# A change to a kernel

A Trainium2 kernel in raw Bass. Each change is traced through the code before it is run; then its result is given, and at the end why.

## The inputs

The reference program's inputs, by name, type and shape:

~~~text
x: float32 [8, 512, 512]
ctx_2048: float32 [8, 64, 512]
mask_BxS2_ik0: int32 [8, 64]
g_xattn: float32 [1]
g_ffn: float32 [1]
L0_xattn_Wq: float32 [512, 512]
L0_xattn_bq: float32 [512]
L0_xattn_Wk: float32 [512, 512]
L0_xattn_bk: float32 [512]
L0_xattn_Wv: float32 [512, 512]
L0_xattn_bv: float32 [512]
L0_xattn_Wo: float32 [512, 512]
L0_xattn_bo: float32 [512]
L0_xattn_ln_gamma: float32 [512]
L0_xattn_ln_beta: float32 [512]
L0_xattn_residual_scale: float32 []
L0_ffn_gate_w: float32 [2048, 512]
L0_ffn_gate_b: float32 [2048]
L0_ffn_val_w: float32 [2048, 512]
L0_ffn_val_b: float32 [2048]
L0_ffn_out_w: float32 [512, 2048]
L0_ffn_out_b: float32 [512]
~~~

## The kernel

This version passes the check below. Parts that the changes do not touch are left out, as marked.

~~~python
import math
from contextlib import ExitStack
import concourse.bass as bass
from concourse import mybir
F32 = mybir.dt.float32
F16 = mybir.dt.float16
BF16 = mybir.dt.bfloat16
I32 = mybir.dt.int32
ALU = mybir.AluOpType
ACT = mybir.ActivationFunctionType
AX = mybir.AxisListType.X
P = 128
# ... lines 13 to 19 left out
HALF = 1536.0
# ... lines 21 to 26 left out
ROUND = 12582912.0 + 0x6600
class Signal:
    def __init__(self, sem, per, first=0):
        self.sem, self.per, self.first = sem, per, first
    def count(self, row, n):
        return (row - self.first) * self.per + n
def build(nc, x, ctx_in, mask, g_x, g_f, Wq, bq, Wk, bk, Wv, bv, Wo, bo, ln_g, ln_b, res_scale,
          gate_w, gate_b, val_w, val_b, out_w, out_b, out):
    B, S, D = x.shape
    T = ctx_in.shape[1]
    F = gate_w.shape[0]
    NH = 16
    HD = D // NH
    KC = D // P
    FC = F // P
    NT = S // P
    CW = 512
    NCH = F // CW
# ... lines 45 to 50 left out
    with es:
        es.enter_context(nc.allow_non_contiguous_dma(reason="small tables"))
        def sb(name, shape, dt=F32):
            return es.enter_context(nc.sbuf_tensor(name, shape, dt))
        def sem(name):
            return es.enter_context(nc.semaphore(name))
        def per_row(name, per, first=0):
            return Signal(sem(name), per, first)
        k_dram = nc.dram_tensor("k_scratch", [P, 2 * KC, B, T], F16, kind="Internal").ap()
        bias_dram = nc.dram_tensor("bias_scratch", [PARTS, 2, F], BF16, kind="Internal").ap()
        v_dram = nc.dram_tensor("v_scratch", [BT, D], F32, kind="Internal").ap()
        ternary = sb("ternary", [P, 3 * KC * F], F16)
# ... lines 63 to 74 left out
        k_cut = area(3).bitcast(F16).rearrange("p (two n) -> p two n", two=2)
# ... lines 76 to 81 left out
        q_parts = room(6).bitcast(F16).rearrange("p (j s) -> p j s", j=NPAIR)
        def high_low(n):
            both = room(n).bitcast(F16).rearrange("p (two k s) -> p two k s", two=2, k=KC)
# ... lines 85 to 87 left out
        cT_both, hT_both = (room(n).bitcast(F16).rearrange("p (k s) -> p k s", k=2 * KC) for n in (7, 8))
# ... lines 89 to 91 left out
        xq32 = room(11)[:, 0:D]
        c_tok = room(11)[:, 2 * D:].rearrange("p (t d) -> p t d", t=2)
        q_whole = c_tok
        hidT = [r.bitcast(F16).rearrange("p (k n) -> p k n", k=FC) for r in (room(2)[:, 0:2 * D], room(3)[:, 2 * D:])]
        hid16 = room(2)[:, 2 * D:].bitcast(F16)
# ... lines 97 to 104 left out
        wq_hi, wq_lo, wo_hi, wo_lo = (sb(n, [P, KC, D], F16) for n in ("wq_hi", "wq_lo", "wo_hi", "wo_lo"))
# ... lines 106 to 109 left out
        unused_abs = valb_b[:, :].bitcast(F16)
        x0 = [xa[:, 0, :], xa[:, 1, :], room(4)[:, 0:D], room(4)[:, D:2 * D]]
        row_max_at = sb("row_max", [1, 5])
        unused_abs_out_w = room(4)[:, 0:2 * D].bitcast(F16)
# ... lines 114 to 126 left out
        kcur = sb("kcur", [P, 2 * NPAIR, 2 * T], F16)
        vcur = sb("vcur", [P, NPAIR, 2 * HD + 2])
        den_inv = sb("den_inv", [P, NT, NH])
        delta = sb("delta", [P, D])
# ... lines 131 to 136 stand in the diff
        ones = sb("ones", [P, P])
        bq_c = sb("bq_c", [P, KC])
# ... lines 139 to 163 left out
        round_c = sb("round_c", [P, 3])
# ... lines 165 to 173 left out
        xscale = sb("xscale", [P, NT])
# ... lines 175 to 180 left out
        psum = es.enter_context(nc.psum_tensor("psum", [P, 8 * CW], F32))
        bank = [psum[:, i * CW:(i + 1) * CW] for i in range(8)]
        psG, psV, psA = bank[0:2], bank[2:4], bank[4:6]
        psT, psO = bank[6], bank[7]
        psPV = psum[:, 4 * CW:6 * CW].rearrange("p (j n) -> p j n", j=NPAIR)
        psPV_first = [psum[:, i * CW:(i + 2) * CW].rearrange("p (j n) -> p j n", j=NPAIR) for i in (0, 2)]
        def half(b):
            return b[:, :].bitcast(F16)
        row_bank, all_max = psT[0:1, P:2 * P], psT[:, 0:5]
        def first_c_bank(t):
            return psA[1] if t % 2 else psT
        def low(ap):
            return ap.bitcast(F16).rearrange("p (n two) -> p n two", two=2)[:, :, 0]
# ... lines 194 to 225 left out
        s_met_sp, s_met_dve, s_met_pool = (sem(f"{e}_waits_met") for e in ("sync", "vector", "pool"))
# ... lines 227 to 273 left out
        xs_ready = per_row("x_scales", NT)
        iv_ready = per_row("inverse_scales", NT)
        iv_part = per_row("inverse_scale_part", NT * PARTS)
# ... lines 277 to 284 stand in the diff
        vb_ready = per_row("val_biased", NT * BIASED_BY_VECTOR)
        hid_ready = per_row("hidden_ready", NT * NCH)
# ... lines 287 to 295 left out
        iT_ready = per_row("inverse_rows_ready", NT)
# ... lines 297 to 303 left out
        def wait(eng, signal, row, n):
            value = signal.count(row, n)
            if isinstance(value, int) and value <= 0:
                return
            eng.wait_ge(signal.sem, value)
        def wait_alone(eng, met, signal, row, n):
            wait(eng, signal, row, n)
            eng.sem_inc(met, 1)
# ... lines 312 to 325 left out
        def ahead(row, t, n):
            return row + (t + n) // NT, (t + n) % NT
# ... lines 328 to 336 left out
        SETUP_BANKS = 4
        IN_TURN = [(name, k) for name in ("wk", "wv", "ctx", "keys", "values", "wq", "wo") for k in range(KC)]
# ... lines 339 to 344 left out
        def _(sp):
# ... lines 346 to 354 left out
            def normed_x(row, t):
                last, u = ahead(row, t, -2)
                wait_alone(sp, s_met_sp, lo_ready, last, u + 1)
                sp.dma_start(xa[:, t % 2, :], x[row, t * P:(t + 1) * P, :]).then_inc(xa_loaded[t % 2].sem, 16)
            def load_keys(row):
                if row is not FIRST + 1:
                    wait_alone(sp, s_met_sp, sc_done, row - 1, NPAIR)
# ... lines 362 to 368 left out
            def residual_x(row, t):
                last, u = ahead(row, t, -2)
                wait_alone(sp, s_met_sp, x1_ready, last, u + 1)
                sp.dma_start(xres[:, t % 2, :], x[row, t * P:(t + 1) * P, :]).then_inc(xt_loaded[t % 2].sem, 16)
            def hidden_T(row, t):
                last, u = ahead(row, t, -2)
                wait_alone(sp, s_met_sp, o_done, last, u + 1)
                for h in range(2):
                    wait_alone(sp, s_met_sp, h16_ready, row, 2 * t + h + 1)
                    sp.dma_start_transpose(hidT[t % 2][:, h * FC // 2:(h + 1) * FC // 2, :],
                                           hid16[:, h * F // 2:(h + 1) * F // 2]).then_inc(hidT_loaded.sem, 16)
            def h_T(row, t):
                if t == 0:
# ... lines 382 to 387 stand in the diff
                wait_alone(sp, s_met_sp, cl_ready, row, t + 1)
                sp.dma_start_transpose(cT_both[:, :, t * P:(t + 1) * P], both16[t % 2]).then_inc(cT_loaded[t % 2].sem, 16)
# ... lines 390 to 396 left out
            def body(b, prev, ffn, att, pre):
                a, c = b + 1, b + 2
                if b is FIRST:
# ... lines 400 to 407 left out
                    normed_x(1, 3)
                    sp.wait_ge(s_wtr, 4)
# ... lines 410 to 415 stand in the diff
                    h_T(1, 3)
                    for t in range(2):
# ... lines 418 to 423 left out
                for t in range(NT):
                    if pre and t == 0 and (prev or not ffn):
                        for u in range(2):
                            normed_x(c, u)
                    if t < 2 and ffn:
                        residual_x(b, t + 2)
                    if t >= 2 and att:
                        residual_x(a, t - 2)
                    if t == 0 and att:
# ... lines 433 to 436 left out
                        wait_alone(sp, s_met_sp, pv_done, a - 1, NT)
# ... lines 438 to 441 left out
                    if prev if t == 0 else ffn:
                        hidden_T(*ahead(b, t, -1))
                    if pre and t in (1, 2):
# ... lines 445 to 455 stand in the diff
                wait_alone(sp, s_met_sp, y_ready, b, t + 1)
# ... lines 457 to 516 left out
        def _(pool):
# ... lines 518 to 524 left out
            G.tensor_copy(eye16[:], eye[:]).then_inc(s_eye, 1)
# ... lines 526 to 544 left out
            def update_start(row, t):
                if row is FIRST + 1 and t == 0:
                    pool.wait_ge(s_tanh, 2)
                wait(pool, xt_loaded[t % 2], row, 16 * (t // 2 + 1))
                G.tensor_tensor(xres[:, t % 2, :], xres[:, t % 2, :], beta_b[:], ALU.add).then_inc(xres_ready.sem, 1)
# ... lines 550 to 556 stand in the diff
                whole, left = inv[:, 0, :], inv[:, 1, :]
                parts = inv_cols[:, t % 2, 0:2 * PARTS * PARTS].rearrange("p (g i j) -> p g i j", g=2, j=PARTS)
# ... lines 559 to 569 left out
            def update_resid(row, t):
# ... lines 571 to 573 left out
                G.tensor_tensor(resid[:, t, :], x1, outb_b[:], ALU.add).then_inc(res_ready.sem, 1)
            def result(row, t):
                wait(pool, ys_ready, row, t + 1)
                G.tensor_tensor(resid[:, t, :], resid[:, t, :], y_part[:, t % 2, :], ALU.add).then_inc(y_ready.sem, 1)
# ... lines 578 to 585 left out
            def body(b, prev, ffn, att, pre):
# ... lines 587 to 602 left out
                if att:
# ... lines 604 to 606 left out
                for t in range(NT):
                    update = att if t == NT - 1 else ffn
                    if update:
                        update_start(*ahead(b, t, 1))
                    if pre:
                        ln1_root(c, t)
                    if prev if t < 2 else ffn:
                        result(*ahead(b, t, -2))
                    attend = att and t == 2
                    if attend:
                        c_low(a, 0)
                    if pre and t == 3:
                        h_low(c, 2)
                    if update:
                        root(*ahead(b, t, 1), 1)
                    if attend:
                        c_low(a, 1)
                    if update:
                        update_inverse(*ahead(b, t, 1))
                    if attend:
                        c_low(a, 2)
                    if update:
                        update_resid(*ahead(b, t, 1))
                    if attend:
                        c_low(a, 3)
                    if pre and t != 2:
# ... lines 633 to 660 left out
        def _(act):
            A = nc.scalar
            def sum_abs(n, c):
# ... lines 664 to 666 left out
                A.activation(unused_abs_out_w if n == 2 else unused_abs, raw_w[n][c], ACT.Abs,
                             accum_out=wsum[:, n, c:c + 1]).then_inc(s_wabs, 1)
            def round_w(n, c):
                act.wait_ge(s_wrec, n + 1)
                A.activation(raw_w[n][c], raw_w[n][c], ACT.Identity, scale=wrec[:, n:n + 1],
                             bias=round_c[:, 0:1]).then_inc(s_wround, 1)
            def weight_copy(n, g):
                act.wait_ge(s_wtr, W_GROUPS * n + g + 1)
                A.activation(weight_T(n, g), half(gate_val_w_bank(n, g)).rearrange("p (k n) -> p k n", k=2), ACT.Identity,
                             bias=round_c[:, 1:2]).then_inc(s_wcopy, 1)
            def norm(row, t):
                wait(act, sh1, row, t + 1)
                tile = x0[t] if row is FIRST + 1 else xa[:, t % 2, :]
                A.activation(tile, tile, ACT.Identity, scale=rstd[:, 0, t:t + 1],
                             bias=shift1[:, t:t + 1]).then_inc(h_ready.sem, 1)
            def first_h_high(t):
                act.wait_ge(s_h0_tr, t + 1)
                A.copy(hT_hi[:, :, t * P:(t + 1) * P],
                       psA[t % 2].rearrange("p (k n) -> p k n", k=KC)).then_inc(s_h0_hi, 1)
            def h_high(row, t):
# ... lines 687 to 695 left out
                A.copy(both16[t % 2][:, 0:D], xa[:, t % 2, :]).then_inc(hi_ready.sem, 1)
            def body(b, prev, ffn, att, pre):
                a, c = b + 1, b + 2
                def silu(t, n):
                    if ffn and not prev and (t, n) == (1, 0):
                        act.wait_ge(s_wtr, 2 * W_GROUPS + 2)
                    wait(act, g_done, b, NCH * t + n + 1)
                    A.activation(gs[:, t % 2, n * CW:(n + 1) * CW], psG[n % 2], ACT.Silu,
                                 scale=dequant[:, t, 0:1]).then_inc(silu_done.sem, 1)
                def quant(row, t):
                    wait(act, hs_ready, row, t + 1)
                    for h in range(2):
# ... lines 708 to 721 stand in the diff
                    older, u = ahead(row, t, -2)
                    wait(act, y_ready, older, u + 1)
                    A.activation(y_part[:, t % 2, :], psO, ACT.Identity,
                                 scale=oscale[:, t:t + 1]).then_inc(ys_ready.sem, 1)
                def hidden_codes(row, t, h):
                    cols = slice(h * F // 2, (h + 1) * F // 2)
                    if h == 0:
                        last, u = ahead(row, t, -1)
                        wait(act, hidT_loaded, last, 16 * 2 * (u + 1))
                    if ffn and not prev and (t, h) == (0, 0):
                        act.wait_ge(s_wtr, 2 * W_GROUPS + 4)
                    wait(act, hq_ready, row, 2 * t + h + 1)
                    A.activation(hid16[:, cols], gs[:, t % 2, cols], ACT.Identity,
                                 bias=round_c[:, 2:3]).then_inc(h16_ready.sem, 1)
                def query(m):
# ... lines 737 to 747 left out
                    A.activation(whole, psA[(m + 1) % 2][:], ACT.Identity, scale=down_q[:, 0:1],
                                 bias=bq_c[:, m:m + 1]).then_inc(qT_ready.sem, 1)
                    wait(act, qT_ready, a, m + 1)
                    A.copy(q_parts[0:P // 2, 2 * m, :], whole[0:P // 2, :])
                    A.copy(q_parts[P // 2:, 2 * m + 1, :], whole[P // 2:, :]).then_inc(qh_ready.sem, 1)
                def exps(js):
                    for j in js:
# ... lines 755 to 757 left out
                        A.activation(probs[:, j, :], psA[(j + 1) % 2][:], ACT.Exp, scale=scur[:, 0:1],
                                     bias=scur[:, 1:2]).then_inc(p_ready.sem, 1)
                def c_high(t):
                    if b is FIRST:
                        act.wait_ge(s_c0_tr, t + 1)
                        A.copy(cT_hi[:, :, t * P:(t + 1) * P],
# ... lines 764 to 767 left out
                    elif pre:
# ... lines 769 to 772 left out
                    A.copy(both16[t % 2][:, 0:D], c_tok[:, t % 2, :]).then_inc(ch_ready.sem, 1)
                def first_row():
# ... lines 775 to 791 left out
                    c_high(2)
                    c_high(3)
# ... lines 794 to 800 stand in the diff
                    h_high(1, 2)
                    h_high(1, 3)
# ... lines 803 to 820 left out
                for t in range(NT):
                    last = ahead(b, t, -1)
                    down = prev if t == 0 else ffn
# ... lines 824 to 839 stand in the diff
                            round_w(2, n - 1)
                        if ffn and not prev and (t, n) == (1, 0):
                            round_w(2, W_CHUNKS - 1)
                        if att and t == 2 and n:
                            c_high(n - 1)
                        if down and n in (CODES_AT, CODES_AT + 1):
                            hidden_codes(*last, n - CODES_AT)
                        if pre and n == 1:
                            norm(c, t)
# ... lines 849 to 860 stand in the diff
                        inverse_rows(*ahead(b, t, 1))
                    if att and t == 2:
                        c_high(NT - 1)
                    if ffn and not prev and t == 0:
                        round_w(2, 2)
                    result_first = attend or not att
                    end = ffn and not att and t == NT - 1
                    if ffn and not result_first:
                        quant(b, t)
                    if down and not end:
                        result(*last)
                    if ffn and result_first and not end:
                        quant(b, t)
            def copy(name, k, dst):
                act.wait_ge(s_pe, TURN[name, k] + 1)
                A.copy(dst[:, k, :], turn_bank(name, k)).then_inc(s_free_act, 1)
            def high(name, n, k, hi):
                act.wait_ge(s_up, n + 1)
                act.wait_ge(s_pe, TURN[name, k] + 1)
                A.activation(hi[:, k, :], turn_bank(name, k), ACT.Identity, scale=up[:, n:n + 1]).then_inc(s_hi, 1)
            def keys(m):
                act.wait_ge(s_pe, TURN["keys", m] + 1)
                A.activation(kv_raw[:, (m // 2 + 1) % 2, m % 2 * D:(m % 2 + 1) * D], turn_bank("keys", m),
                             ACT.Identity, bias=bk_c[:, m:m + 1]).then_inc(s_kraw, 1)
# ... lines 885 to 906 left out
            A.activation(tanh_x[:], gates[:, 0:1], ACT.Tanh)
            A.activation(tanh_f[:], gates[:, 1:2], ACT.Tanh).then_inc(s_tanh, 1)
            def values(r):
                act.wait_ge(s_pe, TURN["values", r] + 1)
                A.copy(v_raw[r // 2][:, r % 2 * D:(r % 2 + 1) * D], turn_bank("values", r)).then_inc(s_free_act, 1)
# ... lines 912 to 917 left out
            A.activation(gamma_b[:], gamma_b[:], ACT.Identity, scale=tanh_x[:, 0:1])
            A.activation(beta_b[:], beta_b[:], ACT.Identity, scale=tanh_x[:, 0:1])
            A.activation(outb_b[:], outb_b[:], ACT.Identity, scale=tanh_f[:, 0:1]).then_inc(s_tanh, 1)
            act.wait_ge(s_up, 4)
            A.activation(k_cut[:, 0, :], kT_all, ACT.Identity, scale=up[:, 3:4]).then_inc(s_khi, 1)
# ... lines 923 to 930 left out
            for q in (2, 3):
                cols = slice(q * QUARTER, (q + 1) * QUARTER)
                A.activation(last_hidden[:, cols], last_hidden[:, cols], ACT.Identity, scale=hscale[:, NT - 1:NT],
                             bias=round_c[:, 0:1]).then_inc(s_end_q[1], 1)
            for q in (2, 3):
                act.wait_ge(s_end_tr[1], q - 1)
                A.activation(hidT[(NT - 1) % 2][:, q * KC:(q + 1) * KC, :].rearrange("p k n -> p (k n)"),
                             half(bank[q])[:, 0:QUARTER], ACT.Identity,
                             bias=round_c[:, 1:2]).then_inc(s_end_T[1], 1)
        @block.vector
        def _(dve):
# ... lines 942 to 952 left out
            def weight_sum(n):
                dve.wait_ge(s_wabs, W_CHUNKS * (n + 1))
                V.tensor_reduce(wsum1[:, n:n + 1], wsum[:, n, :], AX, ALU.add).then_inc(s_wsum, 1)
# ... lines 956 to 969 left out
            def weight_clip(n, c):
                dve.wait_ge(s_wround, sum(g <= (n, c) for g in ROUNDED_BY_SCALAR))
                V.tensor_scalar(raw_w[n][c], raw_w[n][c], ROUND + 1.0, ROUND - 1.0, ALU.min,
                                ALU.max).then_inc(s_wclip, 1)
            def weight_copy(n, g):
# ... lines 975 to 978 left out
                src = half(out_w_bank(g) if n == 2 else gate_val_w_bank(n, g))
# ... lines 980 to 985 left out
                V.tensor_scalar(dst, src, -HALF, None, ALU.add).then_inc(s_wcopy_v, 1)
# ... lines 987 to 996 left out
            def x_stats_var(row, t):
                wait(dve, ag1, row, t + 1)
                V.tensor_scalar(var_e[:, 0, t:t + 1], mv[:, t, 0, 1:2], EPS, None, ALU.add).then_inc(ve1.sem, 1)
# ... lines 1000 to 1019 left out
            def body(b, prev, ffn, att, pre):
                a, c = b + 1, b + 2
                def hidden(t, n):
                    part = gs[:, t % 2, n * CW:(n + 1) * CW]
                    wait(dve, v_done, b, NCH * t + n + 1)
                    if n < BIASED_BY_VECTOR:
                        if not prev and (t, n) == (0, 0):
                            dve.wait_ge(s_vbias, 16)
                        V.scalar_tensor_tensor(out=psV[n % 2], in0=psV[n % 2], scalar=dequant[:, t, 1:2],
                                               in1=valb_b[:, n * CW:(n + 1) * CW],
                                               op0=ALU.mult, op1=ALU.add).then_inc(vb_ready.sem, 1)
                        wait(dve, vb_ready, b, BIASED_BY_VECTOR * t + n + 1)
                        wait(dve, silu_done, b, NCH * t + n + 1)
                        V.tensor_tensor(part, psV[n % 2], part, ALU.mult).then_inc(hid_ready.sem, 1)
                        return
                    wait(dve, silu_done, b, NCH * t + n + 1)
                    V.scalar_tensor_tensor(out=part, in0=psV[n % 2], scalar=dequant[:, t, 1:2], in1=part,
                                           op0=ALU.mult, op1=ALU.mult).then_inc(hid_ready.sem, 1)
                def hidden_max(t, h):
                    wait(dve, hid_ready, b, NCH * t + 2 * h + 2)
                    V.tensor_reduce(hmax[:, t, h:h + 1], gs[:, t % 2, h * F // 2:(h + 1) * F // 2], AX, ALU.max,
                                    apply_absolute_value=True).then_inc(hm_ready.sem, 1)
                def hidden_scale(t):
# ... lines 1043 to 1045 left out
                    wait(dve, hg_ready, b, t + 1)
                    V.reciprocal(hr[:, t:t + 1], hg[:, t:t + 1]).then_inc(hr_ready.sem, 1)
# ... lines 1048 to 1057 stand in the diff
                        wait(dve, wo_done, row, t + 1)
                        V.bn_stats(stats[:, t, 1, :], psA[0]).then_inc(ln_stat.sem, 1)
                    pre_last = pre and update and tx >= 2
                    pre = pre and not pre_last
                    if pre:
                        x_stats_start(c, tx)
                    if update:
                        wait_alone(dve, s_met_dve, ln_stat, row, n)
                        V.bn_aggr(mv[:, t, 1, :], stats[:, t, 1, :]).then_inc(ln_ag.sem, 1)
                    if pre:
                        x_stats_mean(c, tx)
                    if update:
                        wait(dve, ln_ag, row, n)
                        V.tensor_scalar(var_e[:, 1, t:t + 1], mv[:, t, 1, 1:2], rs_down2[:, 0:1], EPS, ALU.mult,
                                        ALU.add).then_inc(ln_ve.sem, 1)
                    if pre:
                        x_stats_var(c, tx)
                    if update:
                        last, u = ahead(row, t, -1)
                        wait(dve, res_ready, last, u + 1)
# ... lines 1078 to 1081 left out
                def new_x(row, t):
# ... lines 1083 to 1085 left out
                    V.scalar_tensor_tensor(out=x1, in0=delta[:], scalar=rstd[:, 1, t:t + 1], in1=xres[:, t % 2, :],
                                           op0=ALU.mult, op1=ALU.add).then_inc(x1_ready.sem, 1)
                def x1_stats(row, t):
# ... lines 1089 to 1094 left out
                    V.tensor_scalar(var_e[:, 2, t:t + 1], mv[:, t, 2, 1:2], EPS, None, ALU.add).then_inc(ln_ve.sem, 1)
                def input_scale(row, t):
                    last, u = ahead(row, t, -1)
                    wait(dve, xq_ready, last, u + 1)
                    V.tensor_scalar(x1c, x1, mv[:, t, 2, 0:1], None, ALU.subtract).then_inc(xc_ready.sem, 1)
                    wait(dve, xc_ready, row, t + 1)
                    V.tensor_reduce(xmax[:, t:t + 1], x1c, AX, ALU.max,
# ... lines 1102 to 1108 left out
                    if b is not FIRST:
                        V.tensor_scalar(dequant[:, t, :], deq[:, 0:2], xg[:, t:t + 1], None, ALU.mult)
# ... lines 1111 to 1116 stand in the diff
                    V.tensor_scalar(both, both, EXP_HI, EXP_LO, ALU.min, ALU.max).then_inc(p_clip.sem, 1)
                def attention_out(t):
# ... lines 1119 to 1122 left out
                    last, u = ahead(a, t, -2)
# ... lines 1124 to 1127 left out
                    else:
                        wait(dve, cl_ready, last, u + 1)
# ... lines 1130 to 1139 left out
                def first_row():
# ... lines 1141 to 1162 left out
                    new_x(0, 0)
                    x1_stats(0, 0)
# ... lines 1165 to 1170 stand in the diff
                    V.tensor_scalar(dequant[:, 0, :], deq[:, 0:2], xg[:, 0:1], None, ALU.mult).then_inc(s_const, 1)
                    x_stats(1, 3)
                    weight_copy(0, 1)
                    weight_copy(0, 3)
# ... lines 1175 to 1181 stand in the diff
                    weight_copy(0, 7)
                    weight_clip(1, 1)
# ... lines 1184 to 1189 left out
                out_w_now = ffn and not prev
                for t in range(NT):
                    nxt, last = ahead(b, t, 1), ahead(b, t, -1)
                    update = att if t == NT - 1 else ffn
                    down = prev if t == 0 else ffn
                    if ffn and t == NT - 1:
# ... lines 1196 to 1198 left out
                    else:
                        statistics(update, pre, *nxt, t)
                    for n in range(NCH):
# ... lines 1202 to 1204 left out
                        if ffn and (t < NT - 1 or n):
# ... lines 1206 to 1208 left out
                        if att and t == 2:
# ... lines 1210 to 1221 left out
                        if n == (1 if ffn and t == NT - 1 else 0):
                            if update:
                                new_x(*nxt)
                            if pre:
# ... lines 1226 to 1229 left out
                        if n == 1:
                            if update:
# ... lines 1232 to 1248 stand in the diff
                        hidden_scale(t)
# ... lines 1250 to 1257 stand in the diff
                        q_low(a, KC - 1)
                    if att and t == 1:
# ... lines 1260 to 1281 left out
            def clean(y, src, one):
                V.tensor_scalar(y, src, FMAX, LIM, ALU.is_gt, ALU.mult)
                then(V.tensor_scalar(one, src, -FMAX, -LIM, ALU.is_lt, ALU.mult))
                then(V.tensor_tensor(y, y, one, ALU.add))
# ... lines 1286 to 1370 left out
            for q in (0, 1):
                cols = slice(q * QUARTER, (q + 1) * QUARTER)
                V.tensor_scalar(last_hidden[:, cols], last_hidden[:, cols], hscale[:, NT - 1:NT], ROUND, ALU.mult,
                                ALU.add).then_inc(s_end_q[0], 1)
            for q in (0, 1):
                dve.wait_ge(s_end_tr[0], q + 1)
                V.tensor_scalar(hidT[(NT - 1) % 2][:, q * KC:(q + 1) * KC, :].rearrange("p k n -> p (k n)"),
                                half(bank[q])[:, 0:QUARTER], -HALF, None, ALU.add).then_inc(s_end_T[0], 1)
            for i, (t, cols) in enumerate(END_PIECES):
# ... lines 1380 to 1384 left out
                V.scalar_tensor_tensor(out=resid[:, t, cols], in0=(psO if t == NT - 2 else psA[0])[:, cols],
                                       scalar=oscale[:, t:t + 1], in1=resid[:, t, cols], op0=ALU.mult,
                                       op1=ALU.add).then_inc(s_end_y, 1)
        @block.tensor
        def _(pe):
            M = nc.tensor
            def weight_total(n):
                pe.wait_ge(s_wsum, n + 1)
                M.matmul(psO[:, n:n + 1], ones[:], wsum1[:, n:n + 1], start=True, stop=True).then_inc(s_wtot, 1)
            def largest_in_a_row(n):
# ... lines 1395 to 1397 left out
                M.transpose(row_bank, amax1[:, n:n + 1], eye[:]).then_inc(s_amaxT, 1)
            def largest_to_all(n):
                pe.wait_ge(s_rmax, n + 1)
                M.matmul(all_max[:, n:n + 1], ones[0:1, :], row_max_at[:, n:n + 1], start=True,
                         stop=True).then_inc(s_amax, 1)
            def weight_transpose(n, g):
# ... lines 1404 to 1416 left out
                for i in range(8):
                    if n < 2:
                        k, r = 2 * (g % 2) + i // KC, i % KC
                        src = low(raw_w[n][g // 2])[:, r * D + k * P:r * D + (k + 1) * P]
                    else:
                        k, r = 8 * (g % 2) + i, g // 2
                        src = low(raw_w[n][r])[:, k * P:(k + 1) * P]
                    ins = M.transpose(half(ps)[:, i * P:(i + 1) * P], src, eye16[:])
                ins.then_inc(s_wtr, 1)
            def first_h_transpose(t):
# ... lines 1427 to 1429 left out
                for k in range(KC):
                    ins = M.transpose(psA[t % 2][:, k * P:(k + 1) * P], x0[t][:, k * P:(k + 1) * P], eye[:])
                ins.then_inc(s_h0_tr, 1)
            bo = bo_parts[:]
            def body(b, prev, ffn, att, pre):
                a, c = b + 1, b + 2
                def gate_val(t, i):
# ... lines 1437 to 1444 stand in the diff
                        for h in range(2):
                            pe.wait_ge(*copied(0, 2 * i + h))
                        pe.wait_ge(*copied(1, max(2 * i + 1, i + 2)))
                    for g, ps, w, done, used in ((0, psG[i % 2], wg, g_done, silu_done),
                                                 (1, psV[i % 2], wv, v_done, hid_ready)):
                        if m > 2:
                            wait(pe, used, b, m - 2)
                        for k in range(KC):
                            biased = g == 0 or i >= BIASED_BY_VECTOR
# ... lines 1454 to 1471 stand in the diff
                        wait(pe, ys_ready, last, u + 1)
                        wait(pe, hidT_loaded, row, 16 * 2 * (t + 1))
                    for k in chunks:
                        ins = M.matmul(psO[:], hidT[t % 2][:, k, :], wo2[:, k, :], start=(k == 0), stop=(k == FC - 1))
                    if FC - 1 in chunks:
                        ins.then_inc(o_done.sem, 1)
                def products(ps, pairs):
                    for n, (lhsT, rhs) in enumerate(pairs):
                        if b is FIRST and rhs is bo:
                            pe.wait_ge(s_bo, 16 * PARTS)
                        ins = M.matmul(ps[:], lhsT, rhs, start=(n == 0), stop=(n == len(pairs) - 1))
                    return ins
                def query(m):
# ... lines 1485 to 1487 left out
                    elif m == 0:
                        if ffn and not prev:
# ... lines 1490 to 1500 left out
                def scores(j):
# ... lines 1502 to 1509 left out
                    M.matmul(psA[(j + 1) % 2][:], kcur[:, j, :], q_parts[:, j, :], start=True, stop=False)
                    M.matmul(psA[(j + 1) % 2][:], kcur[:, NPAIR + j, :], q_parts[:, j, :],
                             start=False, stop=True).then_inc(sc_done.sem, 1)
                def weighted(t):
# ... lines 1514 to 1524 left out
                    for j in range(NPAIR):
                        for e in range(2):
                            half_rows = slice(e * T, (e + 1) * T)
                            ins = M.matmul(sums[half_rows, j, 0:2 * HD + 2],
# ... lines 1529 to 1531 left out
                def first_c_transpose(t):
# ... lines 1533 to 1535 left out
                    for k in range(KC):
                        ins = M.transpose(first_c_bank(t)[:, k * P:(k + 1) * P], c_tok[:, t % 2, k * P:(k + 1) * P],
# ... lines 1538 to 1548 left out
                def first_row():
# ... lines 1550 to 1567 left out
                    for g in range(SETUP_BANKS):
                        weight_transpose(0, g)
# ... lines 1570 to 1576 stand in the diff
                        weight_transpose(1, g)
                if b is FIRST:
                    first_row()
                    return
                out_w_now = ffn and not prev
                for t in range(NT):
                    nxt, last = ahead(b, t, 1), ahead(b, t, -1)
                    update = att if t == NT - 1 else ffn
                    finish = prev if t == 0 else ffn
                    attend = att and t == 2
                    if ffn and t == NT - 1:
                        gate_val(t, 0)
                    if update:
                        if t == 1 and att:
# ... lines 1591 to 1593 left out
                        if not (t == 2 and att) and not (out_w_now and t == 0):
                            project(*nxt)
                    for i in range(NCH):
                        if ffn and (t < NT - 1 or i):
# ... lines 1598 to 1602 left out
                        if att and t == 0:
                            query(i)
                        if out_w_now and t == 0 and i == NCH - 1:
# ... lines 1606 to 1613 left out
                    if att and t == 1:
                        if out_w_now:
                            pe.wait_ge(*copied(2, W_GROUPS - 1))
                        for j in range(NPAIR):
                            scores(j)
                            if finish and j in BETWEEN_SCORES:
                                down(*last, BETWEEN_SCORES[j])
                    before = AFTER_SCORES if att and t == 1 else FC if t == NT - 1 else FC // 2
# ... lines 1622 to 1628 stand in the diff
                        down(*last, range(before, FC))
                    if att and t == 1 and ffn:
                        wait(pe, p_ready, a, NPAIR)
                        project(*ahead(b, t, 2))
            pe.wait_ge(s_eye, 3)
            n_pe = [0]
            def product(what, write):
                n = n_pe[0]
                assert IN_TURN[n] == what
                if n >= SETUP_BANKS:
                    used = IN_TURN[n - SETUP_BANKS]
                    if used in BY_SCALAR:
                        pe.wait_ge(s_free_act, BY_SCALAR[used] + 1)
                    elif used in BY_VECTOR:
                        pe.wait_ge(s_free_dve, BY_VECTOR[used] + 1)
                    else:
                        pe.wait_ge(s_kraw, used[1] + 1)
                write(bank[n % SETUP_BANKS]).then_inc(s_pe, 1)
                n_pe[0] += 1
            def transposed(src, k):
                def write(ps):
                    for r in range(KC):
                        ins = M.transpose(ps[:, r * P:(r + 1) * P], blocks(src)[:, r, k * P:(k + 1) * P], eye[:])
# ... lines 1652 to 1657 left out
            def projected(lhsT, rhs):
                def write(ps):
                    for k in range(KC):
                        ins = M.matmul(ps[:], lhsT(k), rhs(k), start=(k == 0), stop=(k == KC - 1))
# ... lines 1662 to 1665 left out
            def values(r):
                if r == 0:
                    pe.wait_ge(s_qkb, 16 * 3)
                def write(ps):
                    for k in range(KC):
                        M.matmul(ps[:], ctxT_all[:, k, r * P:(r + 1) * P], wvT[:, k, :], start=(k == 0), stop=False)
                    return M.matmul(ps[:], ones[0:1, :], delta[0:1, :], start=False, stop=True)
# ... lines 1673 to 1701 left out
            last_hidden = low(gs[:, (NT - 1) % 2, :])
            for q in (0, 2, 1, 3):
                pe.wait_ge(s_end_q[q // 2], q % 2 + 1)
                for k in range(KC):
                    at = q * QUARTER + k * P
                    ins = M.transpose(half(bank[q])[:, k * P:(k + 1) * P], last_hidden[:, at:at + P], eye16[:])
                ins.then_inc(s_end_tr[q // 2], 1)
            for q in (0, 2, 1, 3):
                pe.wait_ge(s_end_T[q // 2], q % 2 + 1)
                for k in range(q * KC, (q + 1) * KC):
                    ins = M.matmul(psA[0][:], hidT[(NT - 1) % 2][:, k, :], wo2[:, k, :], start=(k == 0),
# ... lines 1713 to 1717 left out
CODES_AT = 0
FIRST = -1
# ... lines 1720 to 1725 stand in the diff
_INS = ['x', 'ctx_2048', 'mask_BxS2_ik0', 'g_xattn', 'g_ffn', 'L0_xattn_Wq', 'L0_xattn_bq', 'L0_xattn_Wk',
        'L0_xattn_bk', 'L0_xattn_Wv', 'L0_xattn_bv', 'L0_xattn_Wo', 'L0_xattn_bo', 'L0_xattn_ln_gamma',
# ... lines 1728 to 1743 left out
~~~

## The check

Each version is built for the chip and then run in the instruction-level simulator with its race detector on. The run must end, and the outputs must be finite and agree with the reference within bounds. A version can fail by a data race, a semaphore race, a deadlock, NaN or inf, wrong values, a read of memory that it has not written, or a refusal by the build. The simulator fills memory that was never written with NaN and refuses most reads of bytes that still belong to an earlier tile. The race detector takes semaphore waits and drains, with what follows from them, as order. Queue order serves between TensorE's matmuls and transposes, except in the row-tile case below; on another engine it does not order a compute instruction's write after an earlier compute instruction's read, whatever the distance. It also counts as data races, when nothing orders them, two engines on one PSUM bank and 32-partition quadrant, reads included; two matmuls from different row tiles of one tiling mode into one bank and quadrant; and two Pool instructions in which different Q7 cores both read or both write the same 16 partitions, the cores being counted from each operand's start partition. A wait on an engine's compute instruction covers its earlier compute instructions. Most reads of SBUF or PSUM bytes last written under another tensor's name are refused, padding included.

## Change 1, to the kernel above

~~~diff
--- before.py
+++ after.py
@@ -131,6 +131,7 @@
         x1_both = sb("x1_both", [P, 2 * D])
         x1, x1c = delta[:], x1_both[:, D:]
         both16 = [r.bitcast(F16) for r in (room(11)[:, D:2 * D], x1_both[:, 0:D])]
+        xq16 = sb("xq16", [P, D], F16)
         xqT = sb("xqT", [P, 2, KC, P], F16)
         eye = sb("eye", [P, P])
         eye16 = sb("eye16", [P, P], F16)
@@ -277,8 +278,9 @@
         iv_left = per_row("inverse_scale_left", NT * (PARTS - 1))
         xq_ready = per_row("x_rounded", NT)
         res_ready = per_row("resid_ready", NT)
-        xq_tr = per_row("xq_transposed", NT)
-        xqT_ready = per_row("xqT_ready", NT)
+        xc16_ready = per_row("x_codes_ready", NT)
+        iv_tr = per_row("inverse_transposed", NT)
+        xqT_loaded = per_row("xqT_loaded", 16 * NT)
         g_done = per_row("gate_product", NT * NCH)
         v_done = per_row("val_product", NT * NCH)
         silu_done = per_row("silu_done", NT * NCH)
@@ -382,6 +384,11 @@
                     wait_alone(sp, s_met_sp, q_done, row - 1, KC)
                 wait_alone(sp, s_met_sp, lo_ready, row, t + 1)
                 sp.dma_start_transpose(hT_both[:, :, t * P:(t + 1) * P], both16[t % 2]).then_inc(hT_loaded[t % 2].sem, 16)
+            def x_T(row, t):
+                last, u = ahead(row, t, -2)
+                wait_alone(sp, s_met_sp, v_done, last, NCH * (u + 1))
+                wait_alone(sp, s_met_sp, xc16_ready, row, t + 1)
+                sp.dma_start_transpose(xqT[:, t % 2, :, :], xq16[:, :]).then_inc(xqT_loaded.sem, 16)
             def c_T(row, t):
                 if t == 0:
                     wait_alone(sp, s_met_sp, wo_done, row - 1, NT)
@@ -410,6 +417,7 @@
                     load_w(2, 0)
                     sp.wait_ge(s_wabs, 2 * W_CHUNKS)
                     sp.dma_start(valb_b[:, :], bcast(val_b[0:F // 2], F // 2)).then_inc(s_vbias, 16)
+                    x_T(0, 0)
                     sp.wait_ge(s_wtr, 6)
                     load_w(2, 1)
                     h_T(1, 2)
@@ -445,11 +453,17 @@
                         normed_x(c, t + 1)
                     if prev if t < 2 else ffn:
                         store(*ahead(b, t, -2))
+                    update = att if t == NT - 1 else ffn
+                    if update and not (att and t == 2) and not (pre and t == 3):
+                        x_T(*ahead(b, t, 1))
                     if att and t == 2:
                         for u in range(NT):
+                            if u == C_T_AHEAD and update:
+                                x_T(*ahead(b, t, 1))
                             c_T(a, u)
                     if pre and t == 3:
                         h_T(c, 2)
+                        x_T(*ahead(b, t, 1))
                     if pre and t != 2:
                         h_T(c, t)
             def store(b, t):
@@ -550,7 +564,7 @@
                 root(row, t, 0)
             def update_inverse(row, t):
                 last, u = ahead(row, t, -2)
-                wait_alone(pool, s_met_pool, xq_tr, last, u + 1)
+                wait_alone(pool, s_met_pool, iv_tr, last, u + 1)
                 wait_alone(pool, s_met_pool, xr_ready, row, t + 1)
                 if row is FIRST + 1 and t == 0:
                     pool.wait_ge(s_const, 3)
@@ -708,14 +722,8 @@
                         cols = slice(h * F // 2, (h + 1) * F // 2)
                         A.activation(gs[:, t % 2, cols], gs[:, t % 2, cols], ACT.Identity,
                                      scale=hscale[:, t:t + 1], bias=round_c[:, 0:1]).then_inc(hq_ready.sem, 1)
-                def round_input(row, t):
-                    last, u = ahead(row, t, -1)
-                    wait(act, xq_tr, last, u + 1)
-                    wait(act, xs_ready, row, t + 1)
-                    A.activation(xq32, x1c, ACT.Identity, scale=xscale[:, t:t + 1],
-                                 bias=round_c[:, 0:1]).then_inc(xq_ready.sem, 1)
                 def inverse_rows(row, t):
-                    wait(act, xqT_ready, row, t + 1)
+                    wait(act, iv_tr, row, t + 1)
                     A.copy(inv_rows[:, t % 2, :], psT[:, 2 * P:3 * P]).then_inc(iT_ready.sem, 1)
                 def result(row, t):
                     wait(act, o_done, row, t + 1)
@@ -794,7 +802,6 @@
                     weight_copy(0, 0)
                     weight_copy(0, 2)
                     sum_abs(1, 3)
-                    round_input(0, 0)
                     round_w(0, 2)
                     norm(1, 2)
                     norm(1, 3)
@@ -824,16 +831,12 @@
                     attend = att and t == 2
                     update = att if t == NT - 1 else ffn
                     for n in range(NCH):
-                        if n == NCH - 1 and t == 0 and update:
-                            round_input(*ahead(b, t, 1))
                         if ffn:
                             silu(t, n)
                         if ffn and not prev and (t, n) == (0, 0):
                             sum_abs(2, W_CHUNKS - 1)
                         if pre and (t, n) == (3, 0):
                             h_high(c, 2)
-                        if n == NCH - 1 and t > 1 and update:
-                            round_input(*ahead(b, t, 1))
                         if att and t == 0:
                             query(n)
                         if ffn and not prev and t == 0 and n in (1, 2):
@@ -849,12 +852,8 @@
                     if att and t == 1:
                         wait(act, mask_set, a, 1)
                         exps(range(2))
-                        if update:
-                            round_input(*ahead(b, t, 1))
                         exps(range(2, NPAIR - 2))
                         exps(range(NPAIR - 2, NPAIR))
-                    if update and t == 1 and not att:
-                        round_input(*ahead(b, t, 1))
                     if pre and t != 2:
                         h_high(c, t)
                     if update:
@@ -1048,10 +1047,6 @@
                     V.tensor_scalar(oscale[:, t:t + 1], hg[:, t:t + 1], deq[:, 2:3], None, ALU.mult)
                     wait(dve, hr_ready, b, t + 1)
                     V.tensor_scalar(hscale[:, t:t + 1], hr[:, t:t + 1], QMAX, None, ALU.mult).then_inc(hs_ready.sem, 1)
-                def xq_T(row, t):
-                    wait(dve, xq_tr, row, t + 1)
-                    V.tensor_scalar(xqT[:, t % 2, :, :].rearrange("p k n -> p (k n)"), half(psT)[:, 0:D], -HALF, None,
-                                    ALU.add).then_inc(xqT_ready.sem, 1)
                 def statistics(update, pre, row, t, tx):
                     n = 2 * t + 1
                     if update:
@@ -1111,6 +1106,14 @@
                     wait(dve, xr_ready, row, t + 1)
                     V.tensor_scalar(xscale[:, t:t + 1], xr[:, t:t + 1], rstd[:, 2, t:t + 1], QMAX, ALU.mult,
                                     ALU.mult).then_inc(xs_ready.sem, 1)
+                def input_codes(row, t):
+                    last, u = ahead(row, t, -1)
+                    wait(dve, xc16_ready, last, u + 1)
+                    wait(dve, xs_ready, row, t + 1)
+                    V.tensor_scalar(xq32, x1c, xscale[:, t:t + 1], ROUND, ALU.mult, ALU.add).then_inc(xq_ready.sem, 1)
+                    wait(dve, xqT_loaded, last, 16 * (u + 1))
+                    wait(dve, xq_ready, row, t + 1)
+                    V.tensor_scalar(xq16[:, :], xq32, -ROUND, None, ALU.add).then_inc(xc16_ready.sem, 1)
                 def bound(i):
                     wait(dve, p_ready, a, 2 * i + 2)
                     both = probs[:, 2 * i:2 * i + 2, :]
@@ -1165,6 +1168,7 @@
                     first_c_low(2)
                     first_c_low(3)
                     input_scale(0, 0)
+                    input_codes(0, 0)
                     weight_sum(1)
                     x_stats(1, 2)
                     weight_scale(1)
@@ -1175,7 +1179,6 @@
                     x_shift(1, 2)
                     x_shift(1, 3)
                     weight_clip(0, 2)
-                    xq_T(0, 0)
                     weight_round(0, 3)
                     weight_clip(1, 0)
                     weight_copy(0, 5)
@@ -1232,17 +1235,15 @@
                                 x1_stats(*nxt)
                             if update and not (att and t == 2):
                                 input_scale(*nxt)
+                                input_codes(*nxt)
                             if ffn and not (out_w_now and t == 1):
                                 hidden_max(t, 0)
                         if n == 2 and update and att and t == 2:
                             input_scale(*nxt)
+                            input_codes(*nxt)
                         if n == 3:
-                            if update and not att:
-                                xq_T(*nxt)
                             if ffn:
                                 hidden_max(t, 1)
-                            if update and att and t >= 2:
-                                xq_T(*nxt)
                         if att and t == 0 and n:
                             q_low(a, n - 1)
                     if ffn:
@@ -1250,8 +1251,6 @@
                     if att and t == 1:
                         for i in range(NPAIR // 4):
                             bound(i)
-                    if update and att and t < 2:
-                        xq_T(*nxt)
                     if out_w_now and t == 0:
                         weight_copy(2, 1)
                     if att and t == 0:
@@ -1437,8 +1436,7 @@
                     m = NCH * t + i + 1
                     cols = slice(i * CW, (i + 1) * CW)
                     if i == 0:
-                        wait(pe, xqT_ready, b, t + 1)
-                        wait(pe, iT_ready, b, t + 1)
+                        wait(pe, xqT_loaded, b, 16 * (t + 1))
                         if t == 0 and not prev:
                             pe.wait_ge(s_brow, 16 * 2 * PARTS)
                     if t == 0 and not prev:
@@ -1454,18 +1452,18 @@
                             ins = M.matmul(ps[:], xqT[:, t % 2, k, :], w[:, k, cols], start=(k == 0),
                                            stop=(k == KC - 1 and not biased))
                         if biased:
+                            if i == 0:
+                                wait(pe, iT_ready, b, t + 1)
                             at = (g * F // 2) + i * CW
                             ins = M.matmul(ps[:], inv_rows[:, t % 2, :], bias_parts[:, at:at + CW],
                                            start=False, stop=True)
                         ins.then_inc(done.sem, 1)
-                def xq_transpose(row, t):
-                    wait(pe, xq_ready, row, t + 1)
-                    codes = low(xq32)
-                    for k in range(KC):
-                        M.transpose(half(psT)[:, k * P:(k + 1) * P], codes[:, k * P:(k + 1) * P], eye16[:])
+                def inverse_transpose(row, t):
+                    last, u = ahead(row, t, -1)
+                    wait(pe, iT_ready, last, u + 1)
                     wait(pe, iv_part, row, PARTS * (t + 1))
                     M.matmul(psT[:, 2 * P:3 * P], inv_cols[:, t % 2, :], eye_b16[:],
-                             start=True, stop=True).then_inc(xq_tr.sem, 1)
+                             start=True, stop=True).then_inc(iv_tr.sem, 1)
                 def down(row, t, chunks):
                     if 0 in chunks:
                         last, u = ahead(row, t, -1)
@@ -1570,7 +1568,7 @@
                     wait(pe, d_ready, 0, 1)
                     project(0, 1)
                     weight_total(1)
-                    xq_transpose(0, 0)
+                    inverse_transpose(0, 0)
                     for g in range(SETUP_BANKS, W_GROUPS):
                         weight_transpose(0, g)
                     for g in range(W_GROUPS):
@@ -1622,7 +1620,7 @@
                     if finish and not (att and t == 1):
                         down(*last, range(before))
                     if update:
-                        xq_transpose(*nxt)
+                        inverse_transpose(*nxt)
                     if out_w_now and t == 0:
                         weight_transpose(2, 1)
                     if finish and before < FC:
@@ -1720,6 +1718,7 @@
 W_CHUNKS = 4
 W_GROUPS = 8
 BIASED_BY_VECTOR = 2
+C_T_AHEAD = 2
 BETWEEN_SCORES = {1: range(0, 5), 2: range(5, 6), 3: range(6, 9), 4: range(9, 10), 5: range(10, 11), 6: range(11, 12)}
 AFTER_SCORES = 12
 OUT_W_EARLY = 2
~~~

### Trace

1. Hunks in order.
- 131: new SBUF `xq16` [P, D] F16, 1024 B per partition.
- 277: `xq_tr` and `xqT_ready` go; `xc16_ready`, `iv_tr` and `xqT_loaded` (16 per tile) come.
- 382, 410, 445: `x_T` on SP transposes `xq16` into `xqT[:, t % 2]`. It is called once in the first row and once per tile afterwards.
- 550: Pool's `update_inverse` waits `iv_tr`.
- 708 to 849: ScalarE loses `round_input`; `inverse_rows` waits `iv_tr`.
- 1048 to 1250: VectorE loses `xq_T` (reads psT) and gains `input_codes` after each `input_scale`.
- 1437, 1454: `gate_val` waits `xqT_loaded` at i == 0 and waits `iT_ready` only before the biased product.
- 1454 to 1622: `inverse_transpose` replaces `xq_transpose`.
- 1720: `C_T_AHEAD = 2`.

2. Are the values the same? `V.tensor_scalar(xq32, x1c, xscale[:, t:t + 1], ROUND, ALU.mult, ALU.add)` gives ROUND plus a code. ROUND is 12609024, below 2^24, in a binade whose step is 1, so the sum is rounded to an integer. Adding `-ROUND` gives a small integer, exact in F16. The old route took the low half, 1536 + code, and subtracted HALF. The codes agree, apart from ties rounded twice on VectorE. All operands lie in SBUF, and the fp16 transpose source is 2 bytes wide, as the Trainium skill's DMA page requires. One scalar operand is [P, 1] and the other an immediate, both legal.

3. Are `xq32`, `xq16`, `x1c` and `xscale` guarded? `wait(dve, xc16_ready, last, u + 1)` precedes the `xq32` write, so the earlier read of it is over. `wait(dve, xqT_loaded, last, 16 * (u + 1))` precedes the `xq16` write, so the DMA has read it. `x1c` is rewritten only after `wait(dve, xq_ready, last, u + 1)`, which is kept and also covers the `xscale` read. For (0, 0) the counts are zero and `wait` returns at once. These four places are ordered.

4. Can two `xqT_loaded` DMAs mix their increments? `x_T(t+1)` waits `xc16_ready(t+1)`, which follows VectorE's wait for the full 16(t+1). So at most one such DMA is in flight. The Trainium skill's DMA page warns of two DMAs sharing one semaphore; that does not arise here. All the printed transposes issue from SP, one stream.

5. `xqT[t % 2]` overwrite: `x_T` waits `v_done` at NCH*(u+1) of tile t-2. Val product i=3 is the last PE read of that half, so this is ordered. For (0, 2) the wait is on (0, 0), count 4.

6. psT: is bank 6 safe? `inverse_transpose(t)` waits `iT_ready` of t-1, so ScalarE's read is over, and VectorE no longer reads psT here. For (0, 0), `iv_part` follows Pool's wait on `xr_ready`, which follows `first_c_low(2)` on VectorE. Whether that helper waits for ScalarE's `c_high(2)` stands in omitted lines. `inv_rows[t % 2]` is rewritten after `iv_tr(t)`, which PE issues after the products of t-2. `inv_cols` waits `iv_tr` of t-2.

7. Does SP stall in a cycle? At t = 0, `x_T(b, 1)` needs `input_codes` of VectorE's n == 1, which needs `xqT_loaded(b, 0)`, issued in the body before. At t = 2, `x_T(b, 3)` stands after `c_T(a, 1)`. That needs Pool's `c_low(a, 1)`, which comes after `root` and needs nothing from `c_T(a, 2)`. At t = 3, Pool does `h_low(c, 2)` before `root(..., 1)`, and SP does `h_T(c, 2)` before `x_T`. In the first row, `x_T(0, 0)` needs `input_codes(0, 0)`, which has no DMA wait. No cycle is visible. The unguarded `x_T` under `pre and t == 3` relies on `pre` implying `att`; the callers are omitted.

8. Which orders left with `xqT_ready`? In `gate_val`, the banks psG[i % 2] and psV[i % 2] are guarded by `if m > 2: wait(pe, used, b, m - 2)`. With t = 0 and i = 0, 1, m is 1 and 2, so neither is guarded there. For a row after the first, what orders those writes behind the previous row's last reads?

Take body b at t = 3, then row a = b+1. The previous uses are m = 15 (psG[0], psV[0]) and m = 16 (psG[1], psV[1]). VectorE reads psV in `hidden(3, 2)` and `hidden(3, 3)`.

Before the change, `xq_T(a, 0)` ran at n == 3 under `if update and att and t >= 2`, after `hidden_max(3, 1)`. That one waits `hid_ready` at 12 + 4 = 16. So `xqT_ready(a, 0)` covered all psV reads and, through `silu_done`, all psG reads.

9. What holds them now? PE waits `xqT_loaded(a, 0)`, which follows `x_T(a, 0)`, then `xc16_ready(a, 0)`. `input_codes(a, 0)` runs on VectorE at n == 1 of t = 3. By its place in the loop, `hidden(3, 2)` and `hidden(3, 3)` come later in VectorE's queue. `x_T`'s other wait is `v_done` of (b, 2), a PE signal. So this wait covers neither read.

10. Does `iT_ready(a, 0)` help? It now stands inside `if biased: if i == 0`, after the k loop has written psG[0] with start=(k == 0), so `silu(3, 2)` is not covered by it at that write. It does precede psV[0], but `inverse_rows(a, 0)` on ScalarE follows `silu(3, 3)`, with `quant(b, 3)` (the wait on `hs_ready`) coming after it when `att` holds. ScalarE has no printed wait there on VectorE's `hidden(3, 2)` or `(3, 3)`.

11. Other PE waits on the way: `gate_val(3, 3)` waits counts of 14. `down` of (b, 2) waits `ys_ready` and `hidT_loaded` for tile 2. `inverse_transpose(a, 0)` waits `iv_part`, fed by `xr_ready` from n == 1. `project(a, 1)`'s waits are omitted, but the statistics they would serve come at the start of t = 3 or at n == 1. `down` of (b, 3) waits for later codes, but comes after `gate_val(a, 0, 0)`. Nothing printed reaches `hid_ready` 15 or 16.

12. So PE's write of psV[0] for (a, 0, 0), and of psV[1] for (a, 0, 1), is unordered with VectorE's reads in the same banks and quadrants. The PSUM page of the Trainium skill says the hardware does not arbitrate such accesses; the detector counts them. psG[0] against `silu(3, 2)` looks open too.

13. Weighing: values, `xq16` reuse, psT and SP order hold as far as printed. The removed `xqT_ready` carried the bank hand-over between rows, and its substitute fires from an earlier point in VectorE's stream. A hidden wait in `project` could still save it. The forecast is a data race on psV (or psG) at the start of the second row's gate and val products.

Verdict before the run: it fails with a data race (chance of passing: 17 in 100).

### Result

The version failed with a data race.

~~~text
PsumBankConflict: PSUM bank conflict (core 0): PE WRITE(psum) and the earlier Activation READ(psum) both use PSUM bank 0, partitions 0-31, and nothing orders them: the earlier instruction is Activation instruction #171 and engine PE is only synchronized with Activation instructions through #169.
Prior Instruction I-1743 : ACT Activation wait:S[gate_product]>=15 out=[dt.float32@arena_set+3072:[[24576, 128], [1, 512]]] in=[dt.float32@psum_set:[[4096, 128], [1, 512]], 0, dt.float32@dequant_set+6:[[8, 128], [1, 1]], 0] func=ActivationFunctionType.Silu  update:S[silu_done]++1
Current Instruction I-5144 :  PE Matmult wait:S[xqT_loaded]>=R[PE_tmp_5141] out=[dt.float32@psum_set:[[4096, 128], [1, 512]]] in=[dt.float16@ternary_set+8192:[[24576, 128], [1, 512]], dt.float16@xqT_set:[[1024, 128], [1, 128]]] start_tensor_calc=True stop_tensor_calc=False tile_size=(128, 128) tile_position=(0, 0) 
~~~

## Trying a fix

Steps 8 and 10 found it and step 12 named the pair: the message's Silu with `gate_product`>=15 is `silu(3, 2)` on bank 0, `psG[0]`; the Matmult waiting `xqT_loaded` is the next row's first gate product. PE reaches only Activation #169, not #171.

~~~diff
--- before.py
+++ after.py
@@ -1446,5 +1446,5 @@
                     for g, ps, w, done, used in ((0, psG[i % 2], wg, g_done, silu_done),
                                                  (1, psV[i % 2], wv, v_done, hid_ready)):
-                        if m > 2:
+                        if m > 2 or prev:
                             wait(pe, used, b, m - 2)
                         for k in range(KC):
~~~

With `prev` set, m = 1 and 2 wait for 16b - 1 and 16b of `silu_done` and `hid_ready`, the previous row's last uses of all four banks. Those uses need only products already issued, so no cycle appears. The first row is unchanged. The remaining risk is another order that `xqT_ready` or `xq_ready` carried into left-out lines, or a fault in later rows that this one hid. Chance of passing: 80 in 100.

The patched version passed the check.

The run confirms that the four added bank waits at a row's start, on `silu_done` and `hid_ready` for m = 1 and 2, remove the reported conflict and bring no deadlock; the patched version was not run on a chip. The patch cures the fault: it orders the reuse itself, and gives up no part of the change. That `prev` is set for every row after the first rests on left-out callers. The `psV` half was not tested alone. No other printed place needs mending.

## Why change 1 failed

The line `if m > 2: wait(pe, used, b, m - 2)` also stands in the passing kernel. There `gate_val` waited `xqT_ready` and `iT_ready` before any product, and these covered the previous row's last reads of the banks.

The rule is the check's PSUM bank rule: two engines on one bank and quadrant must be ordered, reads included. By the PSUM page of the Trainium skill, a chip overlapping these raises `PSUM_COLLISION` and corrupts reads.

The trace in hindsight. The forecast was right. Step 8 decided it, by asking what the unguarded m = 1 and 2 still rested on; step 10 found the reported pair, "`silu(3, 2)` is not covered by it at that write". Step 11 is loose where it says `down` of (b, 2) waits `ys_ready` for tile 2: `ahead(row, t, -1)` makes that wait one for tile 1, and `hidT_loaded` is the one for tile 2. Recounted: 12 + 4 = 16 and 16 - 2 = 14 hold, as does ROUND = 12609024.

Step 9's placing of `hidden(3, 2)` and `hidden(3, 3)` after `input_codes` rests on left-out call lines, as do steps 6 (`c_high(2)`) and 7 (`pre` implying `att`). The result settles step 13's doubt for psG: no hidden wait in `project` saved it. The psV race of step 12 is likely but not reported; the patched version waits `hid_ready` there too.

To carry over. When a change moves a wait or replaces it with one signalled earlier, list every buffer the old wait protected, and check bank reuse at the loop's first trips, where a guard such as `if m > 2` is skipped.
